# Rewriting the semaphore waits of the low-pass convolution kernel as direct per-image counts, with a first-image guard

A Trainium2 kernel in raw Bass, reviewed for correctness before it was run.

## The reference

~~~python
import numpy as np
import jax
import jax.numpy as jnp
def _softmax(x, axis=-1):
    return jax.nn.softmax(x, axis=axis)
def _gelu(x):
    return jax.nn.gelu(x, approximate=True)
def _silu(x):
    return jax.nn.silu(x)
def _sigmoid(x):
    return jax.nn.sigmoid(x)
def _layernorm(x, axis=-1, eps=1e-5):
    m = jnp.mean(x, axis=axis, keepdims=True)
    v = jnp.var(x, axis=axis, keepdims=True)
    return (x - m) / jnp.sqrt(v + eps)
def _scatter_add(tgt, idx, src, axis=0):
    return tgt.at[idx].add(src)
def _segment_sum(src, seg, n):
    return jax.ops.segment_sum(src, seg, n)
kernel_name = 'mk_conv_seq_d1_conv_nhwc768_752565'
def setup_inputs(seed: int = 0):
    np.random.seed(seed)
    _w = jnp.asarray
    def _rec_inputs():
        import jax
        import jax.numpy as jnp
        _gk = jax.random.key(seed)
        x = -4.65e-05 + 0.9999 * jax.random.normal(jax.random.fold_in(_gk, 1), (16, 64, 64, 768), jnp.float32)
        return x
    x = _rec_inputs()
    def _L0_conv_setup():
        import jax, jax.numpy as jnp
        import numpy as np
        RATE = 0.25
        def _low_mask(w, h):
            line = int((w * h * RATE) ** 0.5 // 2)
            m = np.zeros((w, h), dtype=np.float32)
            m[w // 2 - line:w // 2 + line, h // 2 - line:h // 2 + line] = 1.0
            return jnp.asarray(m)
        def fft_low(x):
            xb = jnp.transpose(x, (0, 3, 2, 1))
            w, h = (xb.shape[-2], xb.shape[-1])
            mask = _low_mask(w, h)
            fft = jnp.fft.fftshift(jnp.fft.fft2(xb, norm='forward'), axes=(-2, -1))
            fft = fft * mask
            inv = jnp.fft.ifft2(jnp.fft.ifftshift(fft, axes=(-2, -1)), norm='forward').real
            inv = jnp.abs(inv)
            return jnp.transpose(inv, (0, 3, 2, 1))
        key = jax.random.key(seed)
        k_x, k_w1, k_b1, k_w2, k_b2 = jax.random.split(key, 5)
        B, H, W, C = (16, 64, 64, 768)
        Dh = int(C * 0.25)
        s1 = 1.0 / np.sqrt(C)
        s2 = 1.0 / np.sqrt(Dh)
        return {'x': jax.random.normal(k_x, (B, H, W, C), dtype=jnp.float32), 'W1': jax.random.uniform(k_w1, (Dh, C), jnp.float32, -s1, s1), 'b1': jax.random.uniform(k_b1, (Dh,), jnp.float32, -s1, s1), 'W2': jax.random.uniform(k_w2, (C, Dh), jnp.float32, -s2, s2), 'b2': jax.random.uniform(k_b2, (C,), jnp.float32, -s2, s2)}
    _L0_conv_all = _L0_conv_setup()
    _L0_conv_in = {k: v for k, v in _L0_conv_all.items() if k in ('W1', 'b1', 'W2', 'b2', )}
    del _L0_conv_all
    return {
        "x": x,
        "L0_conv_W1": _L0_conv_in["W1"],
        "L0_conv_b1": _L0_conv_in["b1"],
        "L0_conv_W2": _L0_conv_in["W2"],
        "L0_conv_b2": _L0_conv_in["b2"],
    }
def reference(x, L0_conv_W1, L0_conv_b1, L0_conv_W2, L0_conv_b2):
    import jax
    import jax.numpy as jnp
    def _L0_conv_ref(x, W1, b1, W2, b2):
        import jax, jax.numpy as jnp
        import numpy as np
        RATE = 0.25
        def _low_mask(w, h):
            line = int((w * h * RATE) ** 0.5 // 2)
            m = np.zeros((w, h), dtype=np.float32)
            m[w // 2 - line:w // 2 + line, h // 2 - line:h // 2 + line] = 1.0
            return jnp.asarray(m)
        def fft_low(x):
            xb = jnp.transpose(x, (0, 3, 2, 1))
            w, h = (xb.shape[-2], xb.shape[-1])
            mask = _low_mask(w, h)
            fft = jnp.fft.fftshift(jnp.fft.fft2(xb, norm='forward'), axes=(-2, -1))
            fft = fft * mask
            inv = jnp.fft.ifft2(jnp.fft.ifftshift(fft, axes=(-2, -1)), norm='forward').real
            inv = jnp.abs(inv)
            return jnp.transpose(inv, (0, 3, 2, 1))
        xs = jnp.einsum('bhwc,dc->bhwd', x, W1) + b1
        xs = jax.nn.gelu(xs, approximate=False)
        xs = fft_low(xs)
        xs = jnp.einsum('bhwd,cd->bhwc', xs, W2) + b2
        return x + xs
    def _gn(v, G=32, eps=1e-5):
        B_, H_, W_, C_ = v.shape
        g = v.reshape(B_, H_, W_, G, C_ // G)
        m = jnp.mean(g, axis=(1, 2, 4), keepdims=True)
        s = jnp.var(g, axis=(1, 2, 4), keepdims=True)
        return ((g - m) / jnp.sqrt(s + eps)).reshape(v.shape)
    def _ln_c(v, eps=1e-6):
        m = jnp.mean(v, axis=-1, keepdims=True)
        s = jnp.var(v, axis=-1, keepdims=True)
        return (v - m) / jnp.sqrt(s + eps)
    def _ln_t(v, eps=1e-5):
        m = jnp.mean(v, axis=-1, keepdims=True)
        s = jnp.var(v, axis=-1, keepdims=True)
        return (v - m) / jnp.sqrt(s + eps)
    def _to_tokens(v):
        B_, H_, W_, C_ = v.shape
        return v.reshape(B_, H_ * W_, C_)
    def _from_tokens(t, like):
        return t.reshape(like.shape)
    x = _L0_conv_ref(x, L0_conv_W1, L0_conv_b1, L0_conv_W2, L0_conv_b2)
    return x
_drawn_inputs = setup_inputs
def setup_inputs(seed=0):
    import zlib
    import numpy as np
    out = dict(_drawn_inputs(seed))
    spreads = {}
    factors = {'L0_conv_b1': 8.0}
    for name, (base, spread) in spreads.items():
        noise = np.random.default_rng([zlib.crc32(name.encode()), seed]).standard_normal(out[name].shape)
        drawn = base * np.exp(spread * noise) if base else spread * noise
        out[name] = jnp.asarray(drawn.astype(out[name].dtype))
    for name, factor in factors.items():
        out[name] = (out[name] * factor).astype(out[name].dtype)
    return out
~~~

## The kernel before

This version passed the check below.

~~~python
from contextlib import ExitStack
import concourse.bass as bass
from concourse import mybir
F32 = mybir.dt.float32
F32R = mybir.dt.float32r
ALU = mybir.AluOpType
ACT = mybir.ActivationFunctionType
P = 128
IMAGES, H, W, C, D = 16, 64, 64, 768, 192
KC = C // P
TILES = H * W // P
PAIRS = TILES // 2
GROUP = 4
GROUPS = TILES // GROUP
DB = D - P
HALF = C // 2
BLOCKS = 4
UNITS = TILES * KC // BLOCKS
UPP = UNITS // PAIRS
XT_SLOTS = 4
AHEAD = 2
LAG = 6
HALVES = 2 * TILES
CHUNK = 8
CHUNKS = W // 2 // CHUNK
COLS_LOADS = 16 * 6
YBANKS = 3
def lowpass_kernel(nc, x, w1t, b1, w2t, b2, identity, filter_w, filter_h, corner_in, corner_out, out):
    x_v = x.rearrange("b h w c -> b (h w) c").rearrange("b (t p) c -> b p t c", p=P)
    out_v = out.rearrange("b h w c -> b (h w) c").rearrange("b (t p) c -> b p t c", p=P)
    rows = nc.dram_tensor("filtered_rows", (H, W, D), F32, kind="Internal").ap()
    rows_in = rows.rearrange("(t a) w d -> (a w) t d", a=2)
    ctx = ExitStack()
    with ctx:
        def sb(name, shape, dt=F32):
            return ctx.enter_context(nc.sbuf_tensor(name, shape, dt))
        def sem(name):
            return ctx.enter_context(nc.semaphore(name))
        xs = sb("xs", [P, TILES, C])
        w1s = sb("w1s", [P, KC, 2 * D], F32R)
        w2a_hi = sb("w2a_hi", [P, C], F32R)
        w2a_lo = sb("w2a_lo", [P, C], F32R)
        w2b_hi = sb("w2b_hi", [P, C], F32R)
        w2b_lo = sb("w2b_lo", [P, C], F32R)
        ident = sb("ident", [P, P])
        b1_rows = sb("b1_rows", [P, D])
        fw_hi = sb("fw_hi", [P, P], F32R)
        fw_lo = sb("fw_lo", [P, P], F32R)
        fh = sb("fh", [P, P])
        corner_w = sb("corner_w", [P, 4])
        corner_hw = sb("corner_hw", [P, 4 * P], F32R)
        xt_hi = sb("xt_hi", [P, XT_SLOTS, BLOCKS * P], F32R)
        xt_lo = sb("xt_lo", [P, XT_SLOTS, BLOCKS * P], F32R)
        hid = sb("hid", [P, 2, 2, D])
        hid_hi = sb("hid_hi", [P, 2, 2, D], F32R)
        hid_lo = sb("hid_lo", [P, 2, 2, D], F32R)
        filt = sb("filt", [P, 2, 2, D])
        cols_a = sb("cols_a", [P, 2, CHUNK, P])
        cols_b = sb("cols_b", [P, 2, 4, 2 * DB])
        diff = sb("diff", [P, D])
        corner_acc = sb("corner_acc", [P, D])
        corner = sb("corner", [P, 2 * P], F32R)
        ya_hi = sb("ya_hi", [P, TILES, P], F32R)
        ya_lo = sb("ya_lo", [P, TILES, P], F32R)
        yb = sb("yb", [P, TILES, P], F32R)
        y_abs = sb("y_abs", [P, 2, 4 * P])
        yb1 = sb("yb1", [P, 2, GROUP, P], F32R)
        ps = [ctx.enter_context(nc.psum_tensor(f"ps{n}", [P, 512], F32)) for n in range(8)]
        ps_xt = ps[0:2]
        ps_h = ps[2:4]
        ps_f = ps[4]
        ps_o = ps[5:8]
        ps_corner = ps[3]
        ps_y = [ps[0:3], ps[5:8]]
        s_const = sem("const_loaded")
        s_setup = sem("setup_done")
        s_chain = sem("setup_chain")
        s_x = [sem(f"x_loaded{g}") for g in range(GROUPS)]
        s_t = sem("transposed")
        s_xhi = sem("xt_hi_ready")
        s_xlo = sem("xt_lo_ready")
        s_m1 = sem("mm1_unit_done")
        s_sum = sem("hid_summed")
        s_pre = sem("hid_pre_ready")
        s_gelu = sem("gelu_done")
        s_hlo = sem("hid_lo_ready")
        s_f = sem("filtered_w")
        s_fs = sem("filtered_staged")
        s_fw = [sem(f"rows_written{n}") for n in range(2)]
        s_cols = [sem(f"cols_loaded{n}") for n in range(2)]
        s_diff = sem("corner_diff")
        s_acc = sem("corner_acc_done")
        s_cmm = sem("corner_sums_done")
        s_chi = sem("corner_hi_ready")
        s_corner = sem("corner_ready")
        s_y = sem("y_bank_done")
        s_yhi = sem("y_hi_ready")
        s_ylo = sem("y_lo_ready")
        s_yb1 = sem("yb1_ready")
        s_o = sem("out_half_done")
        s_add = sem("out_half_added")
        s_out = [sem(f"stored{g}") for g in range(GROUPS)]
        block = ctx.enter_context(nc.Block())
        def y_columns(y, c, v):
            return y[:].rearrange("p t (a n) -> p (t a) n", a=4)[:, :, CHUNK * c + 4 * v:CHUNK * c + 4 * v + 4]
        def wait(eng, s, per_image, i, n):
            if isinstance(i, int):
                if per_image * i + n > 0:
                    eng.wait_ge(s, per_image * i + n)
            else:
                eng.wait_ge(s, i * per_image + n)
        def steps(a, c):
            if a and c:
                return [(s - LAG if s >= LAG else None, s if s < PAIRS else None) for s in range(PAIRS + LAG)]
            return [(s if a else None, s if c else None) for s in range(PAIRS)]
        def turns(eng, turn):
            turn(0, True, False)
            with eng.Fori(1, IMAGES) as i:
                turn(i, True, True)
            turn(IMAGES, False, True)
        def unit_ahead(q, j):
            n = UPP * q + j + AHEAD
            return n if n < UNITS else None
        OUT_HALVES = [(0, 1), (2,), (3,)]
        @block.sync
        def _(sp):
            stage = xs[:, TILES - GROUP, :]
            sp.dma_start(xs[:, TILES - 2:TILES, :].rearrange("p t (k d) -> p (t k) d", d=D)[:, 0:KC, :],
                         w1t.rearrange("(k p) d -> p k d", p=P)).then_inc(s_const, 16)
            sp.dma_start(stage, w2t[0:P, :]).then_inc(s_const, 16)
            for r in range(2):
                sp.dma_start(xs[r * DB:(r + 1) * DB, TILES - GROUP + 1, :], w2t[P:D, :]).then_inc(s_const, 16)
            for r in (64, 96):
                sp.dma_start(xs[r:r + 1, TILES - GROUP - 1, :], b2.rearrange("(a c) -> a c", a=1)).then_inc(s_const, 16)
            sp.dma_start(b1_rows[:], b1.partition_broadcast(P)).then_inc(s_const, 16)
            sp.dma_start(ident[:], identity).then_inc(s_const, 16)
            sp.dma_start(xs[:, TILES - GROUP - 2, 0:P], filter_w).then_inc(s_const, 16)
            sp.dma_start(fh[:], filter_h).then_inc(s_const, 16)
            sp.dma_start(corner_w[:], corner_in).then_inc(s_const, 16)
            sp.dma_start(xs[:, TILES - GROUP - 2, P:5 * P], corner_out).then_inc(s_const, 16)
            def load_x(i, g):
                wait(sp, s_out[g], 16, i, 0)
                sp.dma_start(xs[:, GROUP * g:GROUP * (g + 1), :], x_v[i, :, GROUP * g:GROUP * (g + 1), :]).then_inc(s_x[g], 16)
            def store(i, g):
                wait(sp, s_add, HALVES, i, 2 * GROUP * (g + 1))
                sp.dma_start(out_v[i, :, GROUP * g:GROUP * (g + 1), :], xs[:, GROUP * g:GROUP * (g + 1), :]).then_inc(s_out[g], 16)
            def write_rows(i, q):
                wait(sp, s_fs, PAIRS, i, q + 1)
                sp.dma_start(rows_in[:, 2 * q:2 * q + 2, :], filt[:, q % 2, :, :]).then_inc(s_fw[q % 2], 16)
            def read_cols(i, c):
                if c == 0:
                    for n in range(2):
                        wait(sp, s_fw[n], 16 * PAIRS // 2, i, PAIRS // 2 * 16)
                wait(sp, s_y, YBANKS * CHUNKS, i, YBANKS * (c - 1))
                for w2 in range(2):
                    wc = w2 * W // 2 + CHUNK * c
                    hs = slice(w2 * H, (w2 + 1) * H)
                    sp.dma_start(cols_a[hs, c % 2, :, :], rows[:, wc:wc + CHUNK, 0:P]).then_inc(s_cols[c % 2], 16)
                    for v in range(2):
                        sp.dma_start(cols_b[hs, c % 2, :, v * DB:(v + 1) * DB],
                                     rows[:, wc + 4 * v:wc + 4 * v + 4, P:D]).then_inc(s_cols[c % 2], 16)
            def turn(i, a, c):
                if not c:
                    for g in range(GROUPS):
                        if g == GROUPS - 2:
                            sp.wait_ge(s_setup, 1)
                        load_x(i, g)
                pending = []
                for s, (q, r) in enumerate(steps(a, c)):
                    if r is not None and r % 2 == 1:
                        store(i - 1, r // 2)
                        pending.append((s + 1, r // 2))
                    if q is not None and q >= 1:
                        write_rows(i, q - 1)
                    if a and c and pending and pending[0][0] <= s:
                        load_x(i, pending.pop(0)[1])
                if a:
                    for _, g in pending if c else []:
                        load_x(i, g)
                    write_rows(i, PAIRS - 1)
                    for n in range(CHUNKS):
                        read_cols(i, n)
            turns(sp, turn)
            for g in range(GROUPS):
                sp.wait_ge(s_out[g], 16 * IMAGES)
            for n in range(2):
                sp.wait_ge(s_fw[n], 16 * PAIRS // 2 * IMAGES)
        @block.tensor
        def _(pe):
            pe.wait_ge(s_setup, 1)
            def transpose_unit(i, n):
                if n * BLOCKS % (GROUP * KC) == 0:
                    wait(pe, s_x[n * BLOCKS // (GROUP * KC)], 16, i, 16)
                if n >= 2:
                    wait(pe, s_xlo, UNITS, i, n - 1)
                elif n == 0:
                    wait(pe, s_ylo, YBANKS * CHUNKS, i, 0)
                for b in range(BLOCKS):
                    t, k = divmod(BLOCKS * n + b, KC)
                    ins = nc.tensor.transpose(ps_xt[n % 2][:, b * P:(b + 1) * P], xs[:, t, k * P:(k + 1) * P], ident[:])
                ins.then_inc(s_t, 1)
            def mm1_unit(i, n):
                wait(pe, s_xlo, UNITS, i, n + 1)
                for b in range(BLOCKS):
                    t, k = divmod(BLOCKS * n + b, KC)
                    if k == 0:
                        wait(pe, s_pre, TILES, i, t - 1)
                    hi = xt_hi[:, n % XT_SLOTS, b * P:(b + 1) * P]
                    lo = xt_lo[:, n % XT_SLOTS, b * P:(b + 1) * P]
                    nc.tensor.matmul(ps_h[t % 2][:, 0:2 * D], hi, w1s[:, k, :], start=k == 0, stop=False)
                    ins = nc.tensor.matmul(ps_h[t % 2][:, D:2 * D], lo, w1s[:, k, 0:D], start=False, stop=k == KC - 1)
                ins.then_inc(s_m1, 1)
            def filter_w_pair(i, q):
                wait(pe, s_hlo, PAIRS, i, q + 1)
                wait(pe, s_fs, PAIRS, i, q)
                hi, lo = (m[:, q % 2, :, :].rearrange("p t d -> p (t d)") for m in (hid_hi, hid_lo))
                nc.tensor.matmul(ps_f[:, 0:2 * D], fw_hi[:], hi, start=True, stop=False)
                nc.tensor.matmul(ps_f[:, 0:2 * D], fw_lo[:], hi, start=False, stop=False)
                nc.tensor.matmul(ps_f[:, 0:2 * D], fw_hi[:], lo, start=False, stop=True).then_inc(s_f, 1)
            def corner_sums(i):
                wait(pe, s_acc, PAIRS, i, PAIRS)
                wait(pe, s_pre, TILES, i, TILES)
                nc.tensor.matmul(ps_corner[0:4, 0:D], corner_w[:], corner_acc[:], start=True, stop=True).then_inc(s_cmm, 1)
            def filter_h_chunk(i, c):
                banks = ps_y[c % 2]
                wait(pe, s_cols[c % 2], COLS_LOADS * CHUNKS // 2, i, COLS_LOADS * (c // 2 + 1))
                if c == 0:
                    wait(pe, s_corner, 1, i, 1)
                    wait(pe, s_xlo, UNITS, i, UNITS)
                elif c == 1:
                    wait(pe, s_add, HALVES, i, 0)
                else:
                    wait(pe, s_yhi, YBANKS * CHUNKS, i, YBANKS * (c - 1))
                for v in range(2):
                    nc.tensor.matmul(banks[v][:], corner[:, 0:P], corner_hw[:], start=True, stop=False)
                    for m in range(4):
                        ins = nc.tensor.matmul(banks[v][:, m * P:(m + 1) * P], cols_a[:, c % 2, 4 * v + m, :], fh[:],
                                               start=False, stop=m == 3)
                    ins.then_inc(s_y, 1)
                nc.tensor.matmul(banks[2][:], corner[:, P:2 * P], corner_hw[:], start=True, stop=False)
                for m in range(4):
                    ins = nc.tensor.matmul(banks[2][:, m * P:(m + 1) * P], cols_b[:, c % 2, m, :], fh[:],
                                           start=False, stop=m == 3)
                ins.then_inc(s_y, 1)
            def out_half(i, u):
                t, f = divmod(u, 2)
                if u == 0:
                    wait(pe, s_ylo, YBANKS * CHUNKS, i, YBANKS * CHUNKS)
                if u >= 3:
                    wait(pe, s_add, HALVES, i, u - 2)
                o = ps_o[u % 3][:, 0:HALF]
                n = slice(f * HALF, (f + 1) * HALF)
                nc.tensor.matmul(o, ya_hi[:, t, :], w2a_hi[:, n], start=True, stop=False)
                nc.tensor.matmul(o, ya_hi[:, t, :], w2a_lo[:, n], start=False, stop=False)
                nc.tensor.matmul(o, ya_lo[:, t, :], w2a_hi[:, n], start=False, stop=False)
                nc.tensor.matmul(o, yb[:, t, :], w2b_hi[:, n], start=False, stop=False)
                if u % (2 * GROUP) == 0:
                    wait(pe, s_yb1, GROUPS, i, t // GROUP + 1)
                nc.tensor.matmul(o, yb1[:, t // GROUP % 2, t % GROUP, :], w2b_lo[:, n], start=False, stop=True).then_inc(s_o, 1)
            def turn(i, a, c):
                for q, r in steps(a, c):
                    for j in range(UPP):
                        if q is not None:
                            if q == 0 and j == 0:
                                for n in range(AHEAD):
                                    transpose_unit(i, n)
                            if unit_ahead(q, j) is not None:
                                transpose_unit(i, unit_ahead(q, j))
                            mm1_unit(i, UPP * q + j)
                            if j == 1 and q >= 1:
                                filter_w_pair(i, q - 1)
                        if r is not None:
                            for u in OUT_HALVES[j]:
                                out_half(i - 1, 4 * r + u)
                if a:
                    filter_w_pair(i, PAIRS - 1)
                    corner_sums(i)
                    for n in range(CHUNKS):
                        filter_h_chunk(i, n)
            turns(pe, turn)
        @block.scalar
        def _(act):
            def xt_hi_unit(i, n):
                wait(act, s_t, UNITS, i, n + 1)
                wait(act, s_m1, UNITS, i, n - XT_SLOTS + 1)
                nc.scalar.activation(xt_hi[:, n % XT_SLOTS, :], ps_xt[n % 2][:], ACT.Copy).then_inc(s_xhi, 1)
            def gelu_pair(i, q):
                wait(act, s_pre, TILES, i, 2 * q + 2)
                wait(act, s_f, PAIRS, i, q - 1)
                pre = hid[:, q % 2, :, :]
                nc.scalar.activation(hid_hi[:, q % 2, :, :], pre, ACT.Gelu)
                nc.scalar.activation(pre, pre, ACT.Gelu).then_inc(s_gelu, 1)
            def stage_filtered(i, q):
                wait(act, s_f, PAIRS, i, q + 1)
                wait(act, s_fw[q % 2], 16 * PAIRS // 2, i, 16 * (q // 2))
                nc.scalar.activation(filt[:, q % 2, :, :].rearrange("p t d -> p (t d)"), ps_f[:, 0:2 * D], ACT.Copy).then_inc(s_fs, 1)
            def y_hi_bank(i, c, v):
                wait(act, s_y, YBANKS * CHUNKS, i, YBANKS * c + v + 1)
                bank = ps_y[c % 2][v][:].rearrange("p (m n) -> p n m", m=4)
                n = YBANKS * c + v
                wait(act, s_ylo, YBANKS * CHUNKS, i, n - 1)
                nc.scalar.activation(y_abs[:, n % 2, :], ps_y[c % 2][v][:], ACT.Abs)
                if v < 2:
                    nc.scalar.activation(y_columns(ya_hi, c, v), bank, ACT.Abs).then_inc(s_yhi, 1)
                else:
                    nc.scalar.activation(y_columns(yb, c, 0)[0:DB], bank[0:DB], ACT.Abs)
                    nc.scalar.activation(y_columns(yb, c, 1)[DB:P], bank[DB:P], ACT.Abs).then_inc(s_yhi, 1)
            def yb1_group(i, g):
                if g == 0:
                    wait(act, s_yhi, YBANKS * CHUNKS, i, YBANKS * CHUNKS)
                    wait(act, s_ylo, YBANKS * CHUNKS, i, YBANKS * CHUNKS)
                if g >= 2:
                    wait(act, s_o, HALVES, i, 2 * GROUP * (g - 1))
                src = yb[:, GROUP * g:GROUP * (g + 1), :].rearrange("p t (a c v m) -> p (t a) c v m", a=4, v=2, m=4)
                dst = yb1[:, g % 2, :, :].rearrange("p t (a c v m) -> p (t a) c v m", a=4, v=2, m=4)
                nc.scalar.activation(dst[0:DB, :, :, 0, :], src[0:DB, :, :, 0, :].bitcast(F32), ACT.Copy)
                nc.scalar.activation(dst[0:DB, :, :, 1, :], src[DB:P, :, :, 1, :].bitcast(F32), ACT.Copy).then_inc(s_yb1, 1)
            def turn(i, a, c):
                if c:
                    yb1_group(i - 1, 0)
                for q, r in steps(a, c):
                    for j in range(UPP):
                        if q is not None:
                            if q == 0 and j == 0:
                                for n in range(AHEAD):
                                    xt_hi_unit(i, n)
                            if unit_ahead(q, j) is not None:
                                xt_hi_unit(i, unit_ahead(q, j))
                            if q >= 1 and j == 0:
                                gelu_pair(i, q - 1)
                            if q >= 1 and j == 2:
                                stage_filtered(i, q - 1)
                        if r is not None and r % 2 == 0 and j == 1 and r // 2 + 1 < GROUPS:
                            yb1_group(i - 1, r // 2 + 1)
                if a:
                    gelu_pair(i, PAIRS - 1)
                    stage_filtered(i, PAIRS - 1)
                    for n in range(CHUNKS):
                        for v in range(YBANKS):
                            y_hi_bank(i, n, v)
            turns(act, turn)
        @block.vector
        def _(dve):
            chain = [0]
            def link(ins):
                chain[0] += 1
                ins.then_inc(s_chain, 1)
                dve.wait_ge(s_chain, chain[0])
            dve.wait_ge(s_const, 16 * 12)
            w1f = xs[:, TILES - 2:TILES, :].rearrange("p t (k d) -> p (t k) d", d=D)[:, 0:KC, :]
            w2af, w2bf, b2f = (xs[:, TILES - GROUP + n, :] for n in (0, 1, -1))
            fwf = xs[:, TILES - GROUP - 2, 0:P]
            nc.vector.memset(corner[:].bitcast(F32), 0.0)
            nc.vector.memset(w2b_lo[DB:P, :].bitcast(F32), 0.0)
            nc.vector.memset(yb1[DB:P, :, :, :].bitcast(F32), 1.0)
            nc.vector.tensor_copy(w1s[:, :, 0:D], w1f)
            nc.vector.tensor_copy(w2a_hi[:], w2af)
            nc.vector.tensor_copy(w2b_hi[:], w2bf)
            nc.vector.tensor_copy(corner_hw[:], xs[:, TILES - GROUP - 2, P:5 * P])
            link(nc.vector.tensor_copy(fw_hi[:], fwf))
            nc.vector.tensor_tensor(w1s[:, :, D:2 * D], w1f, w1s[:, :, 0:D].bitcast(F32), ALU.subtract)
            nc.vector.tensor_tensor(w2a_lo[:], w2af, w2a_hi[:].bitcast(F32), ALU.subtract)
            nc.vector.tensor_tensor(w2b_lo[0:DB, :], w2bf[0:DB], w2b_hi[0:DB, :].bitcast(F32), ALU.subtract)
            nc.vector.tensor_tensor(fw_lo[:], fwf, fw_hi[:].bitcast(F32), ALU.subtract)
            nc.vector.tensor_copy(w2b_lo[DB:DB + 1, :], b2f[DB:DB + 1])
            link(nc.vector.tensor_copy(w2b_lo[96:97, :], b2f[96:97]))
            nc.vector.tensor_tensor(w2b_lo[96:97, :], b2f[96:97], w2b_lo[96:97, :].bitcast(F32), ALU.subtract).then_inc(s_setup, 1)
            def xt_lo_unit(i, n):
                wait(dve, s_xhi, UNITS, i, n + 1)
                nc.vector.tensor_tensor(xt_lo[:, n % XT_SLOTS, :], ps_xt[n % 2][:], xt_hi[:, n % XT_SLOTS, :].bitcast(F32),
                                        ALU.subtract).then_inc(s_xlo, 1)
            def hid_sum(i, t):
                wait(dve, s_m1, UNITS, i, -(-KC * (t + 1) // BLOCKS))
                if t % 2 == 0:
                    wait(dve, s_acc, PAIRS, i, t // 2 - 1)
                nc.vector.tensor_tensor(hid[:, t // 2 % 2, t % 2, :], ps_h[t % 2][:, D:2 * D], b1_rows[:], ALU.add).then_inc(s_sum, 1)
            def hid_pre(i, t):
                wait(dve, s_sum, TILES, i, t + 1)
                h = hid[:, t // 2 % 2, t % 2, :]
                nc.vector.tensor_tensor(h, ps_h[t % 2][:, 0:D], h, ALU.add).then_inc(s_pre, 1)
            def hid_lo_pair(i, q):
                wait(dve, s_gelu, PAIRS, i, q + 1)
                wait(dve, s_f, PAIRS, i, q - 1)
                nc.vector.tensor_tensor(hid_lo[:, q % 2, :, :], hid[:, q % 2, :, :], hid_hi[:, q % 2, :, :].bitcast(F32),
                                        ALU.subtract).then_inc(s_hlo, 1)
            def corner_split(i):
                wait(dve, s_cmm, 1, i, 1)
                nc.vector.tensor_copy(corner[0:4, 0:D], ps_corner[0:4, 0:D])
                nc.vector.tensor_copy(corner[0:4, D:2 * P], ps_corner[0:4, P:D]).then_inc(s_chi, 1)
                wait(dve, s_chi, 1, i, 1)
                nc.vector.tensor_tensor(corner[32:36, 0:D], ps_corner[0:4, 0:D], corner[0:4, 0:D].bitcast(F32), ALU.subtract)
                nc.vector.tensor_tensor(corner[32:36, D:2 * P], ps_corner[0:4, P:D], corner[0:4, D:2 * P].bitcast(F32),
                                        ALU.subtract).then_inc(s_corner, 1)
            def y_lo_bank(i, c, v):
                wait(dve, s_yhi, YBANKS * CHUNKS, i, YBANKS * c + v + 1)
                bank = y_abs[:, (YBANKS * c + v) % 2, :].rearrange("p (m n) -> p n m", m=4)
                def lo(dst, src, hi):
                    return nc.vector.tensor_tensor(dst, src, hi.bitcast(F32), ALU.subtract)
                if v < 2:
                    lo(y_columns(ya_lo, c, v), bank, y_columns(ya_hi, c, v)).then_inc(s_ylo, 1)
                else:
                    lo(y_columns(yb, c, 0)[DB:P], bank[0:DB], y_columns(yb, c, 0)[0:DB])
                    lo(y_columns(yb, c, 1)[0:DB], bank[DB:P], y_columns(yb, c, 1)[DB:P]).then_inc(s_ylo, 1)
            def add_half(i, u):
                wait(dve, s_o, HALVES, i, u + 1)
                t, f = divmod(u, 2)
                x_half = xs[:, t, f * HALF:(f + 1) * HALF]
                nc.vector.tensor_tensor(x_half, ps_o[u % 3][:, 0:HALF], x_half, ALU.add).then_inc(s_add, 1)
            def turn(i, a, c):
                for q, r in steps(a, c):
                    for j in range(UPP):
                        if q is not None:
                            if q == 0 and j == 0:
                                for n in range(AHEAD):
                                    xt_lo_unit(i, n)
                            if unit_ahead(q, j) is not None:
                                xt_lo_unit(i, unit_ahead(q, j))
                            if q >= 1 and j == 0:
                                hid_lo_pair(i, q - 1)
                            if j >= 1:
                                hid_sum(i, 2 * q + j - 1)
                                hid_pre(i, 2 * q + j - 1)
                        if r is not None:
                            for u in OUT_HALVES[j]:
                                add_half(i - 1, 4 * r + u)
                if a:
                    hid_lo_pair(i, PAIRS - 1)
                    corner_split(i)
                    for n in range(CHUNKS):
                        for v in range(YBANKS):
                            y_lo_bank(i, n, v)
            turns(dve, turn)
        @block.gpsimd
        def _(pool):
            def turn(i, a, c):
                if not a:
                    return
                for q in range(PAIRS):
                    wait(pool, s_gelu, PAIRS, i, q + 1)
                    if q == 0:
                        wait(pool, s_cmm, 1, i, 0)
                        nc.gpsimd.tensor_tensor(corner_acc[:], hid[:, 0, 0, :], hid[:, 0, 1, :], ALU.subtract).then_inc(s_acc, 1)
                        continue
                    wait(pool, s_acc, PAIRS, i, q)
                    nc.gpsimd.tensor_tensor(diff[:], hid[:, q % 2, 0, :], hid[:, q % 2, 1, :], ALU.subtract).then_inc(s_diff, 1)
                    wait(pool, s_diff, PAIRS - 1, i, q)
                    nc.gpsimd.tensor_tensor(corner_acc[:], corner_acc[:], diff[:], ALU.add).then_inc(s_acc, 1)
            turns(pool, turn)
def filters():
    import numpy as np
    n = np.arange(H)
    line = int((W * H * 0.25) ** 0.5 // 2)
    freq = np.arange(-line, line)
    d = n[:, None] - n[None, :]
    real = np.cos(2 * np.pi * freq[:, None, None] * d / H).sum(0) / H
    cos, sin = np.array([1, 0, -1, 0])[n % 4], np.array([0, 1, 0, -1])[n % 4]
    filter_w = np.kron(np.eye(2), real)
    filter_h = np.einsum("uv,hg->uhgv", np.eye(2), real).reshape(P, P)
    corner_in = np.zeros((2, W, 4))
    for a in range(2):
        corner_in[a, :, 2 * a] = cos / (H * W)
        corner_in[a, :, 2 * a + 1] = sin / (H * W)
    spread = np.zeros((P, 4, H, 2))
    for m in range(4):
        for w2 in range(2):
            terms = (-sin * sin[m], sin * cos[m], cos * sin[m], -cos * cos[m])
            for j, term in enumerate(terms):
                spread[j, m, :, w2] = spread[32 + j, m, :, w2] = term
    f = np.float32
    return {"identity": np.eye(P, dtype=f), "filter_w": filter_w.astype(f), "filter_h": filter_h.astype(f),
            "corner_in": corner_in.reshape(P, 4).astype(f), "corner_out": spread.reshape(P, 4 * P).astype(f)}
def kernel(x, L0_conv_W1, L0_conv_b1, L0_conv_W2, L0_conv_b2):
    import numpy as np
    import concourse.bacc as bacc
    from concourse.bass_utils import run_bass_kernel_spmd
    arrays = {
        "x": np.ascontiguousarray(x),
        "w1t": np.ascontiguousarray(np.asarray(L0_conv_W1).T),
        "b1": np.ascontiguousarray(L0_conv_b1),
        "w2t": np.ascontiguousarray(np.asarray(L0_conv_W2).T),
        "b2": np.ascontiguousarray(L0_conv_b2),
        **filters(),
    }
    nc = bacc.Bacc("TRN2", target_bir_lowering=False, num_devices=1, dynamic_dma_scratch_size=1024)
    aps = [nc.dram_tensor(f"{name}_dram", a.shape, mybir.dt.from_np(a.dtype), kind="ExternalInput").ap()
           for name, a in arrays.items()]
    out = nc.dram_tensor("out_dram", arrays["x"].shape, F32, kind="ExternalOutput").ap()
    lowpass_kernel(nc, *aps, out)
    result = run_bass_kernel_spmd(nc, [{f"{name}_dram": a for name, a in arrays.items()}], core_ids=[0])
    return result.results[0]["out_dram"]
~~~

## The change

The kernel runs a 768-to-192 projection, an exact GELU, a separable low-pass filter over both image axes, an absolute value, a projection back and a residual add, pipelined over 16 images on five engines. This version drops the generic `wait` helper and writes each wait as a plain expression in the image index. Waits with nothing to wait for in the first image are skipped through `later(i)`. The first transpose of an image now waits on `s_yhi`, because only the ScalarE reads have to leave the PSUM banks before they are reused.

~~~diff
--- before.py
+++ after.py
@@ -102,14 +102,10 @@
         s_out = [sem(f"stored{g}") for g in range(GROUPS)]
         block = ctx.enter_context(nc.Block())
         def y_columns(y, c, v):
             return y[:].rearrange("p t (a n) -> p (t a) n", a=4)[:, :, CHUNK * c + 4 * v:CHUNK * c + 4 * v + 4]
-        def wait(eng, s, per_image, i, n):
-            if isinstance(i, int):
-                if per_image * i + n > 0:
-                    eng.wait_ge(s, per_image * i + n)
-            else:
-                eng.wait_ge(s, i * per_image + n)
+        def later(i):
+            return not isinstance(i, int) or i > 0
         def steps(a, c):
             if a and c:
                 return [(s - LAG if s >= LAG else None, s if s < PAIRS else None) for s in range(PAIRS + LAG)]
             return [(s if a else None, s if c else None) for s in range(PAIRS)]
@@ -138,21 +134,23 @@
             sp.dma_start(fh[:], filter_h).then_inc(s_const, 16)
             sp.dma_start(corner_w[:], corner_in).then_inc(s_const, 16)
             sp.dma_start(xs[:, TILES - GROUP - 2, P:5 * P], corner_out).then_inc(s_const, 16)
             def load_x(i, g):
-                wait(sp, s_out[g], 16, i, 0)
+                if later(i):
+                    sp.wait_ge(s_out[g], 16 * i)
                 sp.dma_start(xs[:, GROUP * g:GROUP * (g + 1), :], x_v[i, :, GROUP * g:GROUP * (g + 1), :]).then_inc(s_x[g], 16)
             def store(i, g):
-                wait(sp, s_add, HALVES, i, 2 * GROUP * (g + 1))
+                sp.wait_ge(s_add, HALVES * i + 2 * GROUP * (g + 1))
                 sp.dma_start(out_v[i, :, GROUP * g:GROUP * (g + 1), :], xs[:, GROUP * g:GROUP * (g + 1), :]).then_inc(s_out[g], 16)
             def write_rows(i, q):
-                wait(sp, s_fs, PAIRS, i, q + 1)
+                sp.wait_ge(s_fs, PAIRS * i + q + 1)
                 sp.dma_start(rows_in[:, 2 * q:2 * q + 2, :], filt[:, q % 2, :, :]).then_inc(s_fw[q % 2], 16)
             def read_cols(i, c):
                 if c == 0:
                     for n in range(2):
-                        wait(sp, s_fw[n], 16 * PAIRS // 2, i, PAIRS // 2 * 16)
-                wait(sp, s_y, YBANKS * CHUNKS, i, YBANKS * (c - 1))
+                        sp.wait_ge(s_fw[n], 16 * PAIRS // 2 * (i + 1))
+                if c >= 2 or later(i):
+                    sp.wait_ge(s_y, YBANKS * (CHUNKS * i + c - 1))
                 for w2 in range(2):
                     wc = w2 * W // 2 + CHUNK * c
                     hs = slice(w2 * H, (w2 + 1) * H)
                     sp.dma_start(cols_a[hs, c % 2, :, :], rows[:, wc:wc + CHUNK, 0:P]).then_inc(s_cols[c % 2], 16)
@@ -189,49 +187,50 @@
         def _(pe):
             pe.wait_ge(s_setup, 1)
             def transpose_unit(i, n):
                 if n * BLOCKS % (GROUP * KC) == 0:
-                    wait(pe, s_x[n * BLOCKS // (GROUP * KC)], 16, i, 16)
+                    pe.wait_ge(s_x[n * BLOCKS // (GROUP * KC)], 16 * (i + 1))
                 if n >= 2:
-                    wait(pe, s_xlo, UNITS, i, n - 1)
-                elif n == 0:
-                    wait(pe, s_ylo, YBANKS * CHUNKS, i, 0)
+                    pe.wait_ge(s_xlo, UNITS * i + n - 1)
+                elif n == 0 and later(i):
+                    pe.wait_ge(s_yhi, YBANKS * CHUNKS * i)
                 for b in range(BLOCKS):
                     t, k = divmod(BLOCKS * n + b, KC)
                     ins = nc.tensor.transpose(ps_xt[n % 2][:, b * P:(b + 1) * P], xs[:, t, k * P:(k + 1) * P], ident[:])
                 ins.then_inc(s_t, 1)
             def mm1_unit(i, n):
-                wait(pe, s_xlo, UNITS, i, n + 1)
+                pe.wait_ge(s_xlo, UNITS * i + n + 1)
                 for b in range(BLOCKS):
                     t, k = divmod(BLOCKS * n + b, KC)
-                    if k == 0:
-                        wait(pe, s_pre, TILES, i, t - 1)
+                    if k == 0 and (t >= 2 or later(i)):
+                        pe.wait_ge(s_pre, TILES * i + t - 1)
                     hi = xt_hi[:, n % XT_SLOTS, b * P:(b + 1) * P]
                     lo = xt_lo[:, n % XT_SLOTS, b * P:(b + 1) * P]
                     nc.tensor.matmul(ps_h[t % 2][:, 0:2 * D], hi, w1s[:, k, :], start=k == 0, stop=False)
                     ins = nc.tensor.matmul(ps_h[t % 2][:, D:2 * D], lo, w1s[:, k, 0:D], start=False, stop=k == KC - 1)
                 ins.then_inc(s_m1, 1)
             def filter_w_pair(i, q):
-                wait(pe, s_hlo, PAIRS, i, q + 1)
-                wait(pe, s_fs, PAIRS, i, q)
+                pe.wait_ge(s_hlo, PAIRS * i + q + 1)
+                if q >= 1 or later(i):
+                    pe.wait_ge(s_fs, PAIRS * i + q)
                 hi, lo = (m[:, q % 2, :, :].rearrange("p t d -> p (t d)") for m in (hid_hi, hid_lo))
                 nc.tensor.matmul(ps_f[:, 0:2 * D], fw_hi[:], hi, start=True, stop=False)
                 nc.tensor.matmul(ps_f[:, 0:2 * D], fw_lo[:], hi, start=False, stop=False)
                 nc.tensor.matmul(ps_f[:, 0:2 * D], fw_hi[:], lo, start=False, stop=True).then_inc(s_f, 1)
             def corner_sums(i):
-                wait(pe, s_acc, PAIRS, i, PAIRS)
-                wait(pe, s_pre, TILES, i, TILES)
+                pe.wait_ge(s_acc, PAIRS * (i + 1))
+                pe.wait_ge(s_pre, TILES * (i + 1))
                 nc.tensor.matmul(ps_corner[0:4, 0:D], corner_w[:], corner_acc[:], start=True, stop=True).then_inc(s_cmm, 1)
             def filter_h_chunk(i, c):
                 banks = ps_y[c % 2]
-                wait(pe, s_cols[c % 2], COLS_LOADS * CHUNKS // 2, i, COLS_LOADS * (c // 2 + 1))
+                pe.wait_ge(s_cols[c % 2], COLS_LOADS * CHUNKS // 2 * i + COLS_LOADS * (c // 2 + 1))
                 if c == 0:
-                    wait(pe, s_corner, 1, i, 1)
-                    wait(pe, s_xlo, UNITS, i, UNITS)
-                elif c == 1:
-                    wait(pe, s_add, HALVES, i, 0)
-                else:
-                    wait(pe, s_yhi, YBANKS * CHUNKS, i, YBANKS * (c - 1))
+                    pe.wait_ge(s_corner, i + 1)
+                    pe.wait_ge(s_xlo, UNITS * (i + 1))
+                elif c == 1 and later(i):
+                    pe.wait_ge(s_add, HALVES * i)
+                elif c >= 2:
+                    pe.wait_ge(s_yhi, YBANKS * CHUNKS * i + YBANKS * (c - 1))
                 for v in range(2):
                     nc.tensor.matmul(banks[v][:], corner[:, 0:P], corner_hw[:], start=True, stop=False)
                     for m in range(4):
                         ins = nc.tensor.matmul(banks[v][:, m * P:(m + 1) * P], cols_a[:, c % 2, 4 * v + m, :], fh[:],
@@ -244,19 +243,19 @@
                 ins.then_inc(s_y, 1)
             def out_half(i, u):
                 t, f = divmod(u, 2)
                 if u == 0:
-                    wait(pe, s_ylo, YBANKS * CHUNKS, i, YBANKS * CHUNKS)
+                    pe.wait_ge(s_ylo, YBANKS * CHUNKS * (i + 1))
                 if u >= 3:
-                    wait(pe, s_add, HALVES, i, u - 2)
+                    pe.wait_ge(s_add, HALVES * i + u - 2)
                 o = ps_o[u % 3][:, 0:HALF]
                 n = slice(f * HALF, (f + 1) * HALF)
                 nc.tensor.matmul(o, ya_hi[:, t, :], w2a_hi[:, n], start=True, stop=False)
                 nc.tensor.matmul(o, ya_hi[:, t, :], w2a_lo[:, n], start=False, stop=False)
                 nc.tensor.matmul(o, ya_lo[:, t, :], w2a_hi[:, n], start=False, stop=False)
                 nc.tensor.matmul(o, yb[:, t, :], w2b_hi[:, n], start=False, stop=False)
                 if u % (2 * GROUP) == 0:
-                    wait(pe, s_yb1, GROUPS, i, t // GROUP + 1)
+                    pe.wait_ge(s_yb1, GROUPS * i + t // GROUP + 1)
                 nc.tensor.matmul(o, yb1[:, t // GROUP % 2, t % GROUP, :], w2b_lo[:, n], start=False, stop=True).then_inc(s_o, 1)
             def turn(i, a, c):
                 for q, r in steps(a, c):
                     for j in range(UPP):
@@ -280,38 +279,42 @@
             turns(pe, turn)
         @block.scalar
         def _(act):
             def xt_hi_unit(i, n):
-                wait(act, s_t, UNITS, i, n + 1)
-                wait(act, s_m1, UNITS, i, n - XT_SLOTS + 1)
+                act.wait_ge(s_t, UNITS * i + n + 1)
+                if n >= XT_SLOTS or later(i):
+                    act.wait_ge(s_m1, UNITS * i + n - XT_SLOTS + 1)
                 nc.scalar.activation(xt_hi[:, n % XT_SLOTS, :], ps_xt[n % 2][:], ACT.Copy).then_inc(s_xhi, 1)
             def gelu_pair(i, q):
-                wait(act, s_pre, TILES, i, 2 * q + 2)
-                wait(act, s_f, PAIRS, i, q - 1)
+                act.wait_ge(s_pre, TILES * i + 2 * q + 2)
+                if q >= 2 or later(i):
+                    act.wait_ge(s_f, PAIRS * i + q - 1)
                 pre = hid[:, q % 2, :, :]
                 nc.scalar.activation(hid_hi[:, q % 2, :, :], pre, ACT.Gelu)
                 nc.scalar.activation(pre, pre, ACT.Gelu).then_inc(s_gelu, 1)
             def stage_filtered(i, q):
-                wait(act, s_f, PAIRS, i, q + 1)
-                wait(act, s_fw[q % 2], 16 * PAIRS // 2, i, 16 * (q // 2))
+                act.wait_ge(s_f, PAIRS * i + q + 1)
+                if q >= 2 or later(i):
+                    act.wait_ge(s_fw[q % 2], 16 * (PAIRS // 2 * i + q // 2))
                 nc.scalar.activation(filt[:, q % 2, :, :].rearrange("p t d -> p (t d)"), ps_f[:, 0:2 * D], ACT.Copy).then_inc(s_fs, 1)
             def y_hi_bank(i, c, v):
-                wait(act, s_y, YBANKS * CHUNKS, i, YBANKS * c + v + 1)
+                act.wait_ge(s_y, YBANKS * CHUNKS * i + YBANKS * c + v + 1)
                 bank = ps_y[c % 2][v][:].rearrange("p (m n) -> p n m", m=4)
                 n = YBANKS * c + v
-                wait(act, s_ylo, YBANKS * CHUNKS, i, n - 1)
+                if n >= 2 or later(i):
+                    act.wait_ge(s_ylo, YBANKS * CHUNKS * i + n - 1)
                 nc.scalar.activation(y_abs[:, n % 2, :], ps_y[c % 2][v][:], ACT.Abs)
                 if v < 2:
                     nc.scalar.activation(y_columns(ya_hi, c, v), bank, ACT.Abs).then_inc(s_yhi, 1)
                 else:
                     nc.scalar.activation(y_columns(yb, c, 0)[0:DB], bank[0:DB], ACT.Abs)
                     nc.scalar.activation(y_columns(yb, c, 1)[DB:P], bank[DB:P], ACT.Abs).then_inc(s_yhi, 1)
             def yb1_group(i, g):
                 if g == 0:
-                    wait(act, s_yhi, YBANKS * CHUNKS, i, YBANKS * CHUNKS)
-                    wait(act, s_ylo, YBANKS * CHUNKS, i, YBANKS * CHUNKS)
+                    act.wait_ge(s_yhi, YBANKS * CHUNKS * (i + 1))
+                    act.wait_ge(s_ylo, YBANKS * CHUNKS * (i + 1))
                 if g >= 2:
-                    wait(act, s_o, HALVES, i, 2 * GROUP * (g - 1))
+                    act.wait_ge(s_o, HALVES * i + 2 * GROUP * (g - 1))
                 src = yb[:, GROUP * g:GROUP * (g + 1), :].rearrange("p t (a c v m) -> p (t a) c v m", a=4, v=2, m=4)
                 dst = yb1[:, g % 2, :, :].rearrange("p t (a c v m) -> p (t a) c v m", a=4, v=2, m=4)
                 nc.scalar.activation(dst[0:DB, :, :, 0, :], src[0:DB, :, :, 0, :].bitcast(F32), ACT.Copy)
                 nc.scalar.activation(dst[0:DB, :, :, 1, :], src[DB:P, :, :, 1, :].bitcast(F32), ACT.Copy).then_inc(s_yb1, 1)
@@ -365,35 +368,36 @@
             nc.vector.tensor_copy(w2b_lo[DB:DB + 1, :], b2f[DB:DB + 1])
             link(nc.vector.tensor_copy(w2b_lo[96:97, :], b2f[96:97]))
             nc.vector.tensor_tensor(w2b_lo[96:97, :], b2f[96:97], w2b_lo[96:97, :].bitcast(F32), ALU.subtract).then_inc(s_setup, 1)
             def xt_lo_unit(i, n):
-                wait(dve, s_xhi, UNITS, i, n + 1)
+                dve.wait_ge(s_xhi, UNITS * i + n + 1)
                 nc.vector.tensor_tensor(xt_lo[:, n % XT_SLOTS, :], ps_xt[n % 2][:], xt_hi[:, n % XT_SLOTS, :].bitcast(F32),
                                         ALU.subtract).then_inc(s_xlo, 1)
             def hid_sum(i, t):
-                wait(dve, s_m1, UNITS, i, -(-KC * (t + 1) // BLOCKS))
-                if t % 2 == 0:
-                    wait(dve, s_acc, PAIRS, i, t // 2 - 1)
+                dve.wait_ge(s_m1, UNITS * i + -(-KC * (t + 1) // BLOCKS))
+                if t % 2 == 0 and (t >= 4 or later(i)):
+                    dve.wait_ge(s_acc, PAIRS * i + t // 2 - 1)
                 nc.vector.tensor_tensor(hid[:, t // 2 % 2, t % 2, :], ps_h[t % 2][:, D:2 * D], b1_rows[:], ALU.add).then_inc(s_sum, 1)
             def hid_pre(i, t):
-                wait(dve, s_sum, TILES, i, t + 1)
+                dve.wait_ge(s_sum, TILES * i + t + 1)
                 h = hid[:, t // 2 % 2, t % 2, :]
                 nc.vector.tensor_tensor(h, ps_h[t % 2][:, 0:D], h, ALU.add).then_inc(s_pre, 1)
             def hid_lo_pair(i, q):
-                wait(dve, s_gelu, PAIRS, i, q + 1)
-                wait(dve, s_f, PAIRS, i, q - 1)
+                dve.wait_ge(s_gelu, PAIRS * i + q + 1)
+                if q >= 2 or later(i):
+                    dve.wait_ge(s_f, PAIRS * i + q - 1)
                 nc.vector.tensor_tensor(hid_lo[:, q % 2, :, :], hid[:, q % 2, :, :], hid_hi[:, q % 2, :, :].bitcast(F32),
                                         ALU.subtract).then_inc(s_hlo, 1)
             def corner_split(i):
-                wait(dve, s_cmm, 1, i, 1)
+                dve.wait_ge(s_cmm, i + 1)
                 nc.vector.tensor_copy(corner[0:4, 0:D], ps_corner[0:4, 0:D])
                 nc.vector.tensor_copy(corner[0:4, D:2 * P], ps_corner[0:4, P:D]).then_inc(s_chi, 1)
-                wait(dve, s_chi, 1, i, 1)
+                dve.wait_ge(s_chi, i + 1)
                 nc.vector.tensor_tensor(corner[32:36, 0:D], ps_corner[0:4, 0:D], corner[0:4, 0:D].bitcast(F32), ALU.subtract)
                 nc.vector.tensor_tensor(corner[32:36, D:2 * P], ps_corner[0:4, P:D], corner[0:4, D:2 * P].bitcast(F32),
                                         ALU.subtract).then_inc(s_corner, 1)
             def y_lo_bank(i, c, v):
-                wait(dve, s_yhi, YBANKS * CHUNKS, i, YBANKS * c + v + 1)
+                dve.wait_ge(s_yhi, YBANKS * CHUNKS * i + YBANKS * c + v + 1)
                 bank = y_abs[:, (YBANKS * c + v) % 2, :].rearrange("p (m n) -> p n m", m=4)
                 def lo(dst, src, hi):
                     return nc.vector.tensor_tensor(dst, src, hi.bitcast(F32), ALU.subtract)
                 if v < 2:
@@ -401,9 +405,9 @@
                 else:
                     lo(y_columns(yb, c, 0)[DB:P], bank[0:DB], y_columns(yb, c, 0)[0:DB])
                     lo(y_columns(yb, c, 1)[0:DB], bank[DB:P], y_columns(yb, c, 1)[DB:P]).then_inc(s_ylo, 1)
             def add_half(i, u):
-                wait(dve, s_o, HALVES, i, u + 1)
+                dve.wait_ge(s_o, HALVES * i + u + 1)
                 t, f = divmod(u, 2)
                 x_half = xs[:, t, f * HALF:(f + 1) * HALF]
                 nc.vector.tensor_tensor(x_half, ps_o[u % 3][:, 0:HALF], x_half, ALU.add).then_inc(s_add, 1)
             def turn(i, a, c):
@@ -435,16 +439,17 @@
             def turn(i, a, c):
                 if not a:
                     return
                 for q in range(PAIRS):
-                    wait(pool, s_gelu, PAIRS, i, q + 1)
+                    pool.wait_ge(s_gelu, PAIRS * i + q + 1)
                     if q == 0:
-                        wait(pool, s_cmm, 1, i, 0)
+                        if later(i):
+                            pool.wait_ge(s_cmm, i)
                         nc.gpsimd.tensor_tensor(corner_acc[:], hid[:, 0, 0, :], hid[:, 0, 1, :], ALU.subtract).then_inc(s_acc, 1)
                         continue
-                    wait(pool, s_acc, PAIRS, i, q)
+                    pool.wait_ge(s_acc, PAIRS * i + q)
                     nc.gpsimd.tensor_tensor(diff[:], hid[:, q % 2, 0, :], hid[:, q % 2, 1, :], ALU.subtract).then_inc(s_diff, 1)
-                    wait(pool, s_diff, PAIRS - 1, i, q)
+                    pool.wait_ge(s_diff, PAIRS - 1 * i + q)
                     nc.gpsimd.tensor_tensor(corner_acc[:], corner_acc[:], diff[:], ALU.add).then_inc(s_acc, 1)
             turns(pool, turn)
 def filters():
     import numpy as np
~~~

## The check

The check is the build for the chip, then a run in the instruction-level simulator with its race detector on. The run must end, and the outputs must be finite and agree with the reference within bounds. The ways it can end:

A. it passes
B. a data race: two accesses to the same memory (SBUF, PSUM or DRAM) that nothing orders, a PSUM bank conflict among them
C. a semaphore race: a wait that different increments can meet, or an increment or clear that is not ordered with a wait and can change what the wait sees
D. deadlock or hang: instructions wait on each other for ever, whether the build finds the cycle, the simulator stops, or the run times out
E. NaN or inf turns up in an output or on the way
F. wrong values: finite, but they differ from the reference by more than the check allows
G. a read of memory that was never written or still holds another tile's data, or an access out of bounds
H. the build refuses the kernel: no space, an operand or instruction that the hardware rules do not allow, or a check of the builder such as low-precision accumulation
I. the chip stops the program with an error

## The review, before the run

Constants: TILES = 32, PAIRS = 16, UNITS = 48, UPP = 3, CHUNKS = 4, YBANKS = 3, HALVES = 64. Arithmetic, layouts and buffers are unchanged. The risk is in the rewritten targets, the guards and the one changed semaphore.

**Changed semaphore.** `transpose_unit` at n == 0 now waits `s_yhi >= 12*i` instead of `s_ylo`. It protects ps[0] and ps[1], which `ps_y[0]` shares with `ps_xt`. All reads of a y bank are ScalarE activations, and the last carries `s_yhi`. `y_lo_bank` reads only `y_abs`, `ya_hi` and `yb`, all SBUF. ps[2], shared with `ps_h`, is covered because `mm1_unit` follows on PE. ps[5:8] is covered by `out_half`'s full `s_ylo` wait. The Trainium skill's PSUM page asks for ordering by bank and quadrant, and this gives it. Safe.

**Guards.** Each must skip exactly when the old count was zero or less in image 0.
- `mm1_unit`: t-1 > 0 gives t >= 2. Matches.
- `xt_hi_unit`: n-3 > 0 gives n >= 4. Matches.
- `gelu_pair` and `hid_lo_pair`: q >= 2. Match.
- `stage_filtered`: q // 2 > 0 gives q >= 2. Matches.
- `y_hi_bank`: n >= 2. `hid_sum`: t >= 4. `read_cols`: c >= 2. All match.
- `filter_h_chunk`: c == 1 in image 0 falls through to `elif c >= 2` and does not wait, as before.

**Products.** `COLS_LOADS * CHUNKS // 2 * i` is 192*i. `16 * PAIRS // 2 * (i + 1)` is 128*(i+1). `16 * (PAIRS // 2 * i + q // 2)` equals the old count. `YBANKS * (CHUNKS * i + c - 1)` is 12i + 3(c-1). All agree.

**Least trusted place.** In the GpSimd turn:

`pool.wait_ge(s_diff, PAIRS - 1 * i + q)`

The old call was `wait(pool, s_diff, PAIRS - 1, i, q)`, meaning (PAIRS - 1)*i + q = 15i + q. Without parentheses the new target is 16 - i + q.

`s_diff` has one incrementer, the `diff` subtract just above this wait, in the same GpSimd stream. It fires once per q from 1 to 15.

- Image 0, q = 1: one subtract has been issued, so `s_diff` reaches 1. The target is 16 - 0 + 1 = 17. The next increment lies behind this wait on the same engine, so 17 can never be reached.
- Image 1: 15 + q, which happens to equal the correct count.
- Image 2 onwards: 14 + q against the required 30 + q. That is too weak to order the read of `diff` after its write. The Trainium skill's GPSIMD reference says a wait on an instruction's semaphore is what its completion gates. Execution never gets this far.

**How the stall spreads.** `s_acc` stays at 1 after q = 0. `hid_sum(0, 4)` needs `s_acc >= 1` and passes. `hid_sum(0, 6)` needs `s_acc >= 6 // 2 - 1 = 2` and blocks VectorE for good.

`s_pre` then stops at 6. ScalarE stops in `gelu_pair(0, 3)`, which needs `s_pre >= 8`. PE stops too: `mm1_unit` starting tile 8 needs `s_pre >= 7`, and further transposes need VectorE's `s_xlo`. SP stops on `s_fs`. No engine can release GpSimd.

This happens in `turn(0, True, False)`, unrolled before the `Fori`, so the target is the plain integer 17.

**Other outcomes.** The loop version subtracts a multiple of the loop index from an integer. If the expression type refused that, the build would fail first. That is a small chance, since other counts in the kernel already mix integers and the index. No new unordered access appears before the stall. Numerics never come into play.

Chances: A 1%, B 3%, C 2%, D 88%, E 0%, F 1%, G 1%, H 4%, I 0%.

Forecast: D

## The result

The version deadlocked.

~~~text
DeadlockException: Deadlock detected!
simulate(): machine quiescent with 47 timeline(s) still parked — deadlock:
  core 0 I-3332: parked on SemWait { wait: SyncWait { sync_type: semaphore, id: 116, ant_name: Some("hid_pre_ready"), wait_mode: sem_ge_imm, wait_value: Some(8), wait_reg: None }, receive_overhead_ns: 4 }
  core 0 I-4264: parked on SemWait { wait: SyncWait { sync_type: semaphore, id: 126, ant_name: Some("corner_acc_done"), wait_mode: sem_ge_imm, wait_value: Some(2), wait_reg: None }, receive_overhead_ns: 7 }
  core 0 I-4266: parked on DeviceAcquire { device: Engine { engine: DVE, component: WAIT_STAGE }, role: OTHER, parts: DeviceParts { mask: 65535, mode: 0 } }
  core 0 I-4268: parked on DeviceAcquire { device: Engine { engine: DVE, component: WAIT_STAGE }, role: OTHER, parts: DeviceParts { mask: 65535, mode: 0 } }
  core 0 I-4270: parked on DeviceAcquire { device: Engine { engine: DVE, component: WAIT_STAGE }, role: OTHER, parts: DeviceParts { mask: 65535, mode: 0 } }
  core 0 I-4272: parked on DeviceAcquire { device: Engine { engine: DVE, component: WAIT_STAGE }, role: OTHER, parts: DeviceParts { mask: 65535, mode: 0 } }
  core 0 I-4274: parked on DeviceAcquire { device: Engine { engine: DVE, component: WAIT_STAGE }, role: OTHER, parts: DeviceParts { mask: 65535, mode: 0 } }
  core 0 I-4276: parked on DeviceAcquire { device: Engine { engine: DVE, component: WAIT_STAGE }, role: OTHER, parts: DeviceParts { mask: 65535, mode: 0 } }
  core 0 I-5475: parked on SemWait { wait: SyncWait { sync_type: semaphore, id: 125, ant_name: Some("corner_diff"), wait_mode: sem_ge_imm, wait_value: Some(17), wait_reg: None }, receive_overhead_ns: 35 }
  core 0 I-5477: parked on DeviceAcquire { device: Engine { engine: Pool, component: WAIT_STAGE }, role: OTHER, parts: DeviceParts { mask: 65535, mode: 0 } }
  core 0 I-607: parked on DeviceAcquire { device: Engine { engine: PE, component: WAIT_STAGE }, role: OTHER, parts: DeviceParts { mask: 65535, mode: 0 } }
  core 0 I-607: parked on SemWait { wait: SyncWait { sync_type: semaphore, id: 116, ant_name: Some("hid_pre_ready"), wait_mode: sem_ge_imm, wait_value: Some(7), wait_reg: None }, receive_overhead_ns: 29 }
  core 0 I-608: parked on DeviceAcquire { device: Engine { engine: PE, component: WAIT_STAGE }, role: OTHER, parts: DeviceParts { mask: 65535, mode: 0 } }
  core 0 I-609: parked on DeviceAcquire { device: Engine { engine: PE, component: WAIT_STAGE }, role: OTHER, parts: DeviceParts { mask: 65535, mode: 0 } }
[cut]
~~~

## The repair

A later version passed the same check. Against the failing version:

~~~diff
--- before.py
+++ after.py
@@ -163,18 +163,14 @@
                         if g == GROUPS - 2:
                             sp.wait_ge(s_setup, 1)
                         load_x(i, g)
-                pending = []
                 for s, (q, r) in enumerate(steps(a, c)):
                     if r is not None and r % 2 == 1:
                         store(i - 1, r // 2)
-                        pending.append((s + 1, r // 2))
                     if q is not None and q >= 1:
                         write_rows(i, q - 1)
-                    if a and c and pending and pending[0][0] <= s:
-                        load_x(i, pending.pop(0)[1])
+                    if a and c and s % 2 == 0 and 2 <= s <= PAIRS:
+                        load_x(i, s // 2 - 1)
                 if a:
-                    for _, g in pending if c else []:
-                        load_x(i, g)
                     write_rows(i, PAIRS - 1)
                     for n in range(CHUNKS):
                         read_cols(i, n)
@@ -448,7 +444,7 @@
                         continue
                     pool.wait_ge(s_acc, PAIRS * i + q)
                     nc.gpsimd.tensor_tensor(diff[:], hid[:, q % 2, 0, :], hid[:, q % 2, 1, :], ALU.subtract).then_inc(s_diff, 1)
-                    pool.wait_ge(s_diff, PAIRS - 1 * i + q)
+                    pool.wait_ge(s_diff, (PAIRS - 1) * i + q)
                     nc.gpsimd.tensor_tensor(corner_acc[:], corner_acc[:], diff[:], ALU.add).then_inc(s_acc, 1)
             turns(pool, turn)
 def filters():
~~~

## Which parts matter

Each of these was run through the same check:

- only the part of the repair at lines 170 to 177 (from `pending.append((s + 1, r // 2))`) of the failing version: deadlocked, as before
- only the part of the repair at lines 451 to 451 (from `pool.wait_ge(s_diff, PAIRS - 1 * i + q)`) of the failing version: passed the check

## Why

The fault is one line in the GpSimd turn: `pool.wait_ge(s_diff, PAIRS - 1 * i + q)`. The old call `wait(pool, s_diff, PAIRS - 1, i, q)` passed `PAIRS - 1` as one argument, so its target was 15·i + q. Pasted into an expression without parentheses, the multiplication takes only the `1`, and the target becomes 16 − i + q.

`s_diff` is raised only by the subtract into `diff`, in the same engine's stream. In image 0 the order for q = 1 is:

1. The wait on `s_acc` for 1 passes, because q = 0 has raised it to 1.
2. The subtract into `diff` runs and raises `s_diff` to 1.
3. The engine waits for `s_diff` >= 16 − 0 + 1 = 17.
4. The add into `corner_acc`, which would raise `s_acc` to 2, stands after that wait.

The next subtract, for q = 2, is later still, so GpSimd waits on itself. Even all 15 subtracts of image 0 would fall short of 17. The message shows this root: `corner_diff` with `wait_value: Some(17)`.

The other semaphore waits in the message follow from `s_acc` staying at 1:

- VectorE: `hid_sum` for tile 6 needs `s_acc` >= 6 // 2 − 1 = 2, which is `corner_acc_done` at 2. Tiles 0 to 5 are finished, so `s_pre` stands at 6.
- ScalarE: `gelu_pair` for pair 3 needs `s_pre` >= 8.
- PE: unit 12 starts tile 8 (12·4 = 48 = 8·6 blocks) and needs `s_pre` >= 7. `xt_lo_unit` for unit 12 comes before `hid_sum` for tile 6 on VectorE, so PE gets past its `s_xlo` waits and stops exactly here.

The printed `hid_pre_ready` values 8 and 7 are these two. VectorE, ScalarE and PE are victims. None of them raises `s_diff`.

The repair writes `pool.wait_ge(s_diff, (PAIRS - 1) * i + q)`. This is a cure. For image 0 and q = 1 the target is 1, which the subtract just above delivers, and in image i the target counts the 15 subtracts of each earlier image plus q. Run alone, this part passed the check.

The SyncE part has nothing to do with the fault, and run alone it still deadlocked. It also leaves the order of the loads as it was. With `a and c`, the old list queued group r // 2 at odd r = s and loaded it at s + 1. That is group s // 2 − 1 at s = 2, 4, …, 16, which the new condition states directly. The trailing loop over `pending` had nothing left to load.

All other rewritten waits, including the change from `s_ylo` to `s_yhi` in `transpose_unit`, are in the version with only line 451 repaired, and that version passed.

The wrong expression also goes astray later. In image 1 it happens to be right (15 + q). From image 2 it is too low by 16·(i − 1), so it would be met at once. No run got that far, and whether the race detector would object is not run. The message is cut, so SyncE's position is not shown; by the code it stops on `s_fs`.

## On a chip

Yes, by the code: the wait for 17 stands in front of the only further increments of `s_diff`, so no timing can satisfy it. The Trainium skill's page on debugging hangs lists unsatisfiable semaphore waits as a cause of kernel hangs, and such a run would be expected to end in the execution timeout. No chip run is shown.

## The review in hindsight

The review was right in letter and cause. The deciding step was to substitute numbers into the new expression rather than read it as a transcription: "Without parentheses the new target is 16 - i + q". It then counted the increments: "`s_diff` has one incrementer", placed in the same stream ahead of the wait. Those two facts give 17 against 1 at q = 1 of image 0.

It also predicted the follow-on waits that the tool printed: `s_acc` for 2 on VectorE, `s_pre` for 8 on ScalarE and for 7 on PE. Its comparison of the guards and products it listed with the old calls is consistent with the pass of the version in which only line 451 was repaired. The list leaves out the guards in `load_x`, in `transpose_unit`, in `filter_w_pair` and on `s_cmm`.

One small flaw: "Image 2 onwards: 14 + q against the required 30 + q" holds for image 2 only. In image 3 the values are 13 + q and 45 + q, and the gap grows by 16 per image. This did not affect the forecast.

## What to carry to other kernels

When a helper call is inlined into arithmetic, check every argument that was itself an expression: `PAIRS - 1` passed as a factor needs parentheses once it is multiplied. Evaluate each rewritten wait for the first trips, and compare it with the number of increments that can come before it. If the only incrementer is on the waiting engine, any target above what precedes the wait in program order is a deadlock. Do not test at index 1 alone, since the wrong expression here gives the right number there.
